# A change to a kernel

A Trainium2 kernel in raw Bass. Each change is traced through the code before it is run; then its result is given, and at the end why.

## The inputs

From the reference program:

~~~python
kernel_name = 'mk_hybrid_d2_jaxref_r8_2f08df'
~~~

The reference program's inputs, by name, type and shape:

~~~text
L0_attn_a_hidden_states: float32 [1, 1024, 256]
L0_attn_a_Wq: float32 [256, 256]
L0_attn_a_bq: float32 [256]
L0_attn_a_Wk: float32 [256, 256]
L0_attn_a_bk: float32 [256]
L0_attn_a_Wv: float32 [256, 256]
L0_attn_a_bv: float32 [256]
L0_attn_a_Wo: float32 [256, 256]
L0_attn_a_bo: float32 [256]
L0_attn_a_truth_gate: float32 [1]
L0_attn_a_balance_gate: float32 [1]
L0_attn_a_order_gate: float32 [1]
L0_attn_a_justice_gate: float32 [1]
L0_attn_a_harmony_gate: float32 [1]
L0_attn_b_Wq: float32 [256, 192]
L0_attn_b_Wk: float32 [256, 192]
L0_attn_b_Wv: float32 [256, 384]
L0_attn_b_Wa: float32 [256, 6]
L0_attn_b_Wb: float32 [256, 6]
L0_attn_b_Wg: float32 [256, 384]
L0_attn_b_Wo: float32 [384, 256]
L0_attn_b_conv_wq: float32 [192, 4]
L0_attn_b_conv_wk: float32 [192, 4]
L0_attn_b_conv_wv: float32 [384, 4]
L0_attn_b_A_log: float32 [6]
L0_attn_b_dt_bias: float32 [6]
L0_attn_b_norm_weight: float32 [64]
L0_ffn_W_up: float32 [1024, 256]
L0_ffn_W_gate: float32 [1024, 256]
L0_ffn_W_down: float32 [256, 1024]
L1_attn_a_key: float32 [2, 256, 256]
L1_attn_a_value: float32 [2, 256, 256]
L1_attn_a_Wqkv: float32 [768, 256]
L1_attn_a_Wproj: float32 [256, 256]
L1_attn_a_bproj: float32 [256]
L1_attn_b_Wqd: float32 [256, 64]
L1_attn_b_Wqu: float32 [64, 256]
L1_attn_b_Wqr: float32 [64, 1024]
L1_attn_b_Wkvd: float32 [256, 64]
L1_attn_b_Wku: float32 [64, 256]
L1_attn_b_Wvu: float32 [64, 256]
L1_attn_b_Wkr: float32 [256, 64]
L1_attn_b_Wo: float32 [256, 256]
L1_ffn_gate_w: float32 [8, 256]
L1_ffn_w_up: float32 [704, 256]
L1_ffn_w_gate: float32 [704, 256]
L1_ffn_w_down: float32 [256, 704]
L1_ffn_up_A: float32 [8, 16, 256]
L1_ffn_up_B: float32 [8, 704, 16]
L1_ffn_gate_A: float32 [8, 16, 256]
L1_ffn_gate_B: float32 [8, 704, 16]
L1_ffn_down_A: float32 [8, 16, 704]
L1_ffn_down_B: float32 [8, 256, 16]
~~~

## The kernel

This version passes the check below. Parts that the changes do not touch are left out, as marked.

~~~python
from contextlib import ExitStack
import numpy as np
import concourse.bass as bass
from concourse import mybir
F32 = mybir.dt.float32
BF16 = mybir.dt.bfloat16
U32 = mybir.dt.uint32
ALU = mybir.AluOpType
ACT = mybir.ActivationFunctionType
AX = mybir.AxisListType
P = 128
S = 1024
# ... lines 13 to 16 left out
NH2 = S // HALF
# ... lines 18 to 37 left out
        self.psum = self.ps("psum", [P, 8, HALF], F32)
# ... lines 39 to 55 left out
class Norm:
    PAIRS, BEHIND = NT // 2, 3
    def __init__(self, core, tag, scope, room=None):
        self.core, sem = core, lambda n: core.sem(f"{tag}_next_{n}")
# ... lines 60 to 65 left out
        core = self.core
# ... lines 67 to 76 left out
        core, two = self.core, slice(2 * p, 2 * p + 2)
# ... lines 78 to 85 left out
    def act(self, act):
        core = self.core
        def take(p):
            act.wait_ge(self.turned, p + 1)
            act.activation(core.XNT[:, :, 2 * p * P:(2 * p + 2) * P],
                           core.psum[:, p, :].rearrange("p (f n) -> p f n", f=KT), ACT.Copy).then_inc(self.taken, 1)
# ... lines 92 to 156 left out
class Ternary:
    HEADS_EACH, FROM = HEADS // 3, 1
    def __init__(self, core, sources, scope):
        self.core, self.sources = core, sources
# ... lines 161 to 165 left out
        core, n = self.core, KT * DE // SLICES
# ... lines 167 to 171 left out
        self.half = core.sb("half_scales", [P, 2], F32, scope)
# ... lines 173 to 193 left out
    def pool(self, pool):
# ... lines 195 to 199 left out
        for i, signs in enumerate((self.ups, self.gates, self.downs)):
# ... lines 201 to 220 left out
def ternary_ffn(nc, core, tag, weights, loads):
    scale, ups, gates, downs = weights.scale, weights.ups, weights.gates, weights.downs
    X, XNT, psum = core.X, core.XNT, core.psum
# ... lines 224 to 227 left out
    with ExitStack() as tmp:
# ... lines 229 to 237 left out
        with nc.Block() as block:
# ... lines 239 to 242 left out
            def _(pe):
                for u, (e, half) in enumerate(units):
# ... lines 245 to 249 left out
                    for j, w in enumerate((ups, gates)):
# ... lines 251 to 267 left out
            def _(act):
                for half in range(NH2):
                    for k in range(KT):
                        act.activation(XP[:, 0, k, cols(half)], XNT[:, k, cols(half)], ACT.Copy).then_inc(x_high, 1)
                    for k in range(KT):
                        act.wait_ge(x_rest, half * KT + k + 1)
                        act.activation(XP[:, 1, k, cols(half)], xr[:, k, cols(half)], ACT.Copy).then_inc(x_mid, 1)
                for u in range(len(units) + 2):
# ... lines 276 to 281 left out
                    if 1 <= u <= len(units):
                        e, half = units[u - 1]
                        act.wait_ge(hid, u)
                        act.activation(HP[:, 0, e, cols(half)], h32[:, (u - 1) % 2, :], ACT.Copy).then_inc(h_high, 1)
                    if u >= 2:
                        e, half = units[u - 2]
                        act.wait_ge(h_rest, u - 1)
                        act.activation(HP[:, 1, e, cols(half)], hr[:, u % 2, :], ACT.Copy).then_inc(h_mid, 1)
# ... lines 290 to 332 left out
def attention_heads(nc, core, tag, causal, V, O, q_max, k_max, keys, queries, shift_row, exp_kw,
                    shift_dt, mask=None, head_loads=None, prep=None, rope=None, aside=None):
    psum, ident = core.psum, core.ident
# ... lines 336 to 357 left out
    in_ring = {item: i for i, item in enumerate(ring)}
# ... lines 359 to 363 left out
    with ExitStack() as tmp:
# ... lines 365 to 380 left out
        with nc.Block() as block:
# ... lines 382 to 399 left out
            def _(pe):
# ... lines 401 to 404 left out
                def max_scores(m):
# ... lines 406 to 408 left out
                    for i, (a, b) in enumerate(pieces(qt)):
# ... lines 410 to 489 left out
            def _(dve):
                def row_max(m):
                    h, qt = m // NT, m % NT
                    for i, (a, b) in enumerate(pieces(qt)):
# ... lines 494 to 566 left out
            def _(act):
                def keep_out(h):
# ... lines 569 to 571 left out
                    act.activation(oT[:, h % 2, :], psum[:, PVB, 0:D], ACT.Copy).then_inc(o_kept, 1)
# ... lines 573 to 611 left out
def attention16(nc, core, tag, early, wv_d, wo_d, biases, gates, pos_d, next_loads, aside=None):
    X, XNT, psum, ident = core.X, core.XNT, core.psum, core.ident
    sem = lambda n: core.sem(f"{tag}_{n}")
    wq, wk, first_loaded, _ = early
    with ExitStack() as tmp:
# ... lines 617 to 619 left out
        with ExitStack() as tmp2:
# ... lines 621 to 636 left out
            hi, r1, mid, lo = (sem(n) for n in ("high", "rest", "middle", "low"))
# ... lines 638 to 642 left out
            def loads(sp):
                if gates is not None:
                    sp.dma_start(bqk[:].rearrange("p w k -> p (w k)"), biases["bqk"]).then_inc(gates_loaded, 16)
                    for i, name in enumerate(("justice", "order")):
# ... lines 647 to 653 left out
            class Prep:
# ... lines 655 to 689 left out
                def act(act):
                    def keep_full(n, half):
                        which, f = ORDER[n] // 2, ORDER[n] % 2
                        act.wait_ge(qk_ready, NH2 * n + half + 1)
                        if n >= 2:
                            act.wait_ge(r1, n - 1)
                            act.wait_ge(hi, n - 1)
# ... lines 697 to 701 left out
                    def high(n):
                        act.wait_ge(full_done, NH2 * (n + 1))
                        act.activation(parts[:, ORDER[n], 0, :], full[:, n % 2, :], ACT.Copy).then_inc(hi, 1)
                    def middle(n):
                        act.wait_ge(r1, n + 1)
                        act.activation(parts[:, ORDER[n], 1, :], rest[:, n % 2, :], ACT.Copy).then_inc(mid, 1)
                    def keep_v(t):
                        act.wait_ge(v_ready, 2 * (t // 2) + 2)
                        act.activation(V[:, t, :, 0:HD], psum[:, 4 + t // 2, (t % 2) * D:(t % 2 + 1) * D].rearrange(
                            "p (h d) -> p h d", d=HD), ACT.Copy,
# ... lines 712 to 733 left out
                def split(eng, n):
                    eng.wait_ge(hi, n + 1)
                    if n >= 2:
                        eng.wait_ge(lo, n - 1)
# ... lines 738 to 741 left out
                def split_low(eng, n):
                    eng.wait_ge(mid, n + 1)
                    eng.tensor_tensor(parts[:, ORDER[n], 2, :], rest[:, n % 2, :], parts[:, ORDER[n], 1, :],
                                      ALU.subtract).then_inc(lo, 1)
# ... lines 746 to 775 left out
            class Stacks:
                @staticmethod
                def stack(sp, h):
# ... lines 779 to 787 left out
                    sp.wait_ge(hi, n + 1)
                    copies(QS, f, 0, ROWS_012, 3)
                    sp.wait_ge(hi, n + 2)
# ... lines 791 to 795 left out
                    sp.wait_ge(lo, n + 1)
                    copies(QS, f, 2, ROWS_0, 1)
                    sp.wait_ge(lo, n + 2)
# ... lines 799 to 821 left out
def project_out(nc, core, tag, O, wo, next_loads, tiles=KT, OT=None, xn=None):
    X, psum, ident = core.X, core.psum, core.ident
    turned, kept, ready, added = (core.sem(f"{tag}_{n}") for n in ("o_turned", "o_features", "proj", "added"))
    with ExitStack() as tmp:
        OT = core.sb("attended_features", [P, tiles, S], F32, tmp) if OT is None else OT
        norm = Norm(core, tag, tmp, xn)
        with nc.Block() as block:
# ... lines 829 to 852 left out
            def _(act):
                for n in range(NH2 * tiles):
                    half, f = n // tiles, n % tiles
                    act.wait_ge(turned, n + 1)
                    act.activation(OT[:, f, half * HALF:(half + 1) * HALF], psum[:, n % 4, :],
                                   ACT.Copy).then_inc(kept, 1)
# ... lines 859 to 866 left out
GH, GK, GV = 6, 32, 64
# ... lines 868 to 877 left out
NBT = 3
CB = GH * (S // P) // NBT
# ... lines 880 to 895 left out
def gated_delta(nc, core, tag, d, early):
    def keep_busy(pe, bank_of, n):
        for _ in range(n):
            pe.matmul(psum[:, bank_of, :], ident[:], XNT[:, 0, 0:HALF], start=True, stop=True)
    X, XNT, psum, ident = core.X, core.XNT, core.psum, core.ident
    sem = lambda n: core.sem(f"{tag}_{n}")
    with ExitStack() as tmp:
# ... lines 903 to 915 left out
        with ExitStack() as mid_scope:
# ... lines 917 to 926 left out
            group = lambda q: slice(q * T32, (q + 1) * T32)
# ... lines 928 to 931 left out
            def compact_diagonals(act, pair):
                n, s = slot_of(2 * NT * pair)
                for q in range(4):
                    act.activation(AD[n][group(q), s:s + 2 * NT, :], EA[group(q), 2 * NT * pair:2 * NT * (pair + 1), group(q)],
                                   ACT.Copy).then_inc(compact[n], 1)
# ... lines 937 to 979 left out
            with ExitStack() as tmp2:
# ... lines 981 to 984 left out
                with ExitStack() as tmp3:
# ... lines 986 to 1001 left out
                    with nc.Block() as block:
# ... lines 1003 to 1056 left out
                        def _(act):
# ... lines 1058 to 1061 left out
                            for f in range(NF + 1):
# ... lines 1063 to 1065 left out
                                if f < NF:
                                    act.wait_ge(proj, f + 1)
                                    act.activation(Y[:, f, :], psum[:, 2 * (f % 2):2 * (f % 2) + 2, :
                                                                    ].rearrange("p a n -> p (a n)"),
                                                   ACT.Copy, scale=cw[:, f, TAPS - 1:TAPS]).then_inc(tapped, 1)
                                for t in GATES[f]:
                                    gate(t)
                                if f >= 1:
                                    for half in range(NH2):
# ... lines 1075 to 1080 left out
                                        act.activation(YT[:, 4 * half:4 * half + 4, (f - 1) * P:f * P],
                                                       psum[:, 4 + n % 2, :].rearrange("p (t n) -> p t n", t=4),
                                                       ACT.Copy).then_inc(kept, 1)
# ... lines 1084 to 1112 left out
                with ExitStack() as tmp3:
# ... lines 1114 to 1122 left out
                    with nc.Block() as block:
# ... lines 1124 to 1137 left out
                        def _(pe):
# ... lines 1139 to 1145 left out
                            keep_busy(pe, 7, 5)
                        @block.scalar
                        def _(act):
# ... lines 1149 to 1160 left out
                            act.activation(GT[:], psum[0:NT * GH, 2, 0:P], ACT.Copy).then_inc(gt_kept, 1)
# ... lines 1162 to 1208 left out
            with ExitStack() as tmp2:
# ... lines 1210 to 1224 left out
                with nc.Block() as block:
                    @block.gpsimd
                    def _(pool):
                        pool.memset(AD[1][:, GCH[1]:, :], 0.0)
                        for n, b in enumerate(blocks):
# ... lines 1230 to 1233 left out
                        for i, (o, src, f, w) in enumerate(((QE, QE, fk[:, 1], GK), (KBE[:], KD, fk[:, 3], GK))):
# ... lines 1235 to 1239 left out
                    def _(pe):
# ... lines 1241 to 1252 left out
                        def p_and_a(n):
# ... lines 1254 to 1259 left out
                            if n in (0, 2, 4):
                                keep_busy(pe, 2 + 2 * (n % 3), 1)
# ... lines 1262 to 1269 left out
                        for n in range(EACH):
                            if n == 2:
                                keep_busy(pe, 2, 1)
# ... lines 1273 to 1276 left out
                    def _(act):
                        def keep(n):
# ... lines 1279 to 1281 left out
                            act.activation(o[0:w, f, half * HALF:(half + 1) * HALF], psum[0:w, n % 2, :],
                                           ACT.Copy).then_inc(kept[0], 1)
# ... lines 1284 to 1294 left out
                            keep(4 + 2 * i)
                            decays(2 * i + 2)
                            if i == len(blocks) // 2 - 2:
                                keep(4 + 2 * i + 2)
                            decays(2 * i + 3)
                            if i in (2, 4):
                                act.wait_ge(a_done, 2 * i)
                                compact_diagonals(act, i // 2 - 1)
                    @block.vector
                    def _(dve):
                        four = lambda a: a.rearrange("p (a j) n -> p a j n", a=2)
                        def keep(n):
                            o, i, f, half = turns[n]
                            w = P if f == 0 else QKW - P
                            dve.wait_ge(turned, n + 1)
                            dve.tensor_copy(o[0:w, f, half * HALF:(half + 1) * HALF], psum[0:w, n % 2, :]
                                            ).then_inc(kept[1], 1)
                        def products(n):
                            c = of(blocks[n])
                            dve.wait_ge(e_exp, n + 1)
                            dve.wait_ge(pa_in, n + 1)
                            dve.tensor_tensor(four(PT[:, c]), slot(n)[:, :, :, 0], four(EA[:, c]), ALU.mult).then_inc(p_done, 1)
                            dve.wait_ge(p_done, n + 1)
                            dve.scalar_tensor_tensor(four(EA[:, c]), slot(n)[:, :, :, 1], -1.0, four(EA[:, c]),
                                                     ALU.mult, ALU.mult).then_inc(a_done, 1)
                        keep(1)
                        keep(3)
                        products(0)
                        keep(5)
                        products(1)
                        for i in range(len(blocks) // 2 - 1):
                            products(2 * i + 2)
                            keep(7 + 2 * i)
                            products(2 * i + 3)
            norm_scope.close()
            TT = core.sb("t_inverse_transposed", [P, GH * NT, P], F32, mid_scope)
            nWT = core.sb("minus_w_features", [P, 2, S], F32, mid_scope)
            with ExitStack() as tmp2:
                sb2 = lambda n, shape, dt=F32: core.sb(n, shape, dt, tmp2)
                T64 = sb2("t_first_half", [P, GH * NT, P // 2])
                X32 = sb2("a_times_t", [P, NBT, CB, T32])
                zeroed, kept_busy = sem("zeroed"), 4
                x16_in, x16_kept, y16_in, t32_done = (sem(n) for n in ("x16_in", "x16_kept", "y16_in", "t32_done"))
                columns_placed = sem("t_columns_placed")
                rows_placed, joined, y64_kept = ([sem(f"{n}_{b}") for b in range(NBT)] for n in
                                                 ("t_rows_placed", "other_blocks_joined", "y64_kept"))
                x_in, x_kept, y_in, w_in, w_kept = (sem(n) for n in ("x_in", "x_kept", "y_in", "w_in", "w_kept"))
                x64_in, x64_kept, y64_in = (sem(n) for n in ("x64_in", "x64_kept", "y64_in"))
                joined_first = sem("first_blocks_joined")
                W_OF = ((range(0, 4), P), (range(4, GH), QKW - P))
                chunks = lambda b: range(b * CB, (b + 1) * CB)
                blk = lambda b: slice(b * CB, (b + 1) * CB)
                bank = lambda b, i: psum[:, 2 * (b % BANKS) + i, 0:CB * T32].rearrange("p (c n) -> p c n", n=T32)
                last_half = lambda a, half: a[:, 2 * CB:].rearrange("p (h t) n -> p h t n", t=NT)[:, :, 4 * half:4 * half + 4]
                last_bank = lambda half: psum[:, 4 + half, :].rearrange("p (h t n) -> p h t n", t=4, n=P // 2)
                half_bank = lambda b: psum[:, 2 * (b % BANKS):2 * (b % BANKS) + 2, :].rearrange("p a (c n) -> p (a c) n", n=P // 2)[:, 0:CB]
                lo, hi = slice(0, P // 2), slice(P // 2, P)
                BANKS = 3
                def t_rows(q, c):
                    n, s = slot_of(c)
                    return AD[n][group(q), s, :]
                def t_columns(q, c):
                    n, s = slot_of(c)
                    return MA[n][group(q), s, :]
                X16 = lambda b: X32[:, b].rearrange("p c n -> p (c n)")
                sixteen = lambda a: a.rearrange("p (c n) -> p c n", n=T16)
                def keep_x16(act, b):
                    act.wait_ge(x16_in, b + 1)
                    act.activation(X16(b)[:, 0:CB * T16], psum[:, 2 * b, 0:CB * T16], ACT.Copy).then_inc(x16_kept, 1)
                def add_y16(dve, b):
                    n, s = slot_of(b * CB)
                    dve.wait_ge(y16_in, b + 1)
                    o = AD[n][:, s:s + CB, 0:T16]
                    dve.scalar_tensor_tensor(o, sixteen(psum[:, 2 * b + 1, 0:CB * T16]), high_half[:, 0:1], o,
                                             ALU.mult, ALU.add).then_inc(t32_done, 1)
                def place_rows(copy, b, **kw):
                    n, s = slot_of(b * CB)
                    for q in (0, 1):
                        copy(T64[group(q), blk(b), group(q)], AD[n][group(q), s:s + CB, :], **kw).then_inc(rows_placed[b], 1)
                def place_columns(copy, b, **kw):
# ... lines 1375 to 1382 stand in the diff
                with nc.Block() as block:
                    @block.tensor
                    def _(pe):
                        def w_features(f, half):
                            for b in (range(2), (2,))[f]:
                                pe.wait_ge(y64_kept[b], half + 1 if f else 1)
                                pe.wait_ge(joined[b], 2)
                                pe.wait_ge(columns_placed, 4 * b + 4)
                            if f:
                                pe.wait_ge(w_kept, half + 1)
                            for j in range(4):
                                t = 4 * half + j
                                for h in W_OF[f][0]:
                                    last = pe.matmul(psum[32 * (h % 4):32 * (h % 4) + 32, 6 + half, j * P:(j + 1) * P],
                                                     KBE[:, t, h, :], TT[:, h * NT + t, :], start=True, stop=True)
                            last.then_inc(w_in, 1)
                        def x16(b):
                            pe.wait_ge(t_turned[slot_of(b * CB)[0]], 1)
                            for i, c in enumerate(chunks(b)):
                                for q in range(4):
                                    last = pe.matmul(psum[group(q), 2 * b, i * T16:(i + 1) * T16], EA[group(q), c, group(q)],
                                                     t_rows(q, c)[:, 0:T16], start=True, stop=True)
                            last.then_inc(x16_in, 1)
                        def y16(b):
                            pe.wait_ge(t_turned[slot_of(b * CB)[0]], 2)
                            pe.wait_ge(x16_kept, b + 1)
                            for i, c in enumerate(chunks(b)):
                                for q in range(4):
                                    last = pe.matmul(psum[group(q), 2 * b + 1, i * T16:(i + 1) * T16], t_columns(q, c),
                                                     X16(b)[group(q), i * T16:(i + 1) * T16], start=True, stop=True)
                            last.then_inc(y16_in, 1)
                        def x32(b):
                            pe.wait_ge(t32_done, b + 1)
                            for i, c in enumerate(chunks(b)):
                                for q in (0, 2):
                                    last = pe.matmul(bank(b, 0)[group(q + 1), i], EA[group(q), c, group(q + 1)],
                                                     t_rows(q, c), start=True, stop=True)
                            last.then_inc(x_in, 1)
                        def y32(b):
# ... lines 1422 to 1430 stand in the diff
                            last.then_inc(y_in, 1)
                        def x64_waits(b):
                            pe.wait_ge(zeroed, 4)
                            pe.wait_ge(rows_placed[b], 2)
                            pe.wait_ge(joined_first, b + 1)
                            pe.wait_ge(joined[b], 2)
                        def x64(b, i):
                            c = b * CB + i
                            last = pe.matmul(half_bank(b)[hi, i], EA[lo, c, hi], T64[lo, c], start=True, stop=True)
                            if i == CB - 1:
                                last.then_inc(x64_in, 1)
                        def x64_last(half, i):
                            c = 2 * CB + NT * (i // 4) + 4 * half + i % 4
                            last = pe.matmul(last_bank(half)[hi, i // 4, i % 4], EA[lo, c, hi], T64[lo, c],
                                             start=True, stop=True)
                            if i == CB // 2 - 1:
                                last.then_inc(x64_in, 1)
                        def y64_waits(b):
                            pe.wait_ge(x64_kept, b + 1)
                            pe.wait_ge(columns_placed, 4 * min(b, 2) + 4)
                        def y64(b, i):
                            c = b * CB + i
                            last = pe.matmul(half_bank(b)[lo, i], T64[hi, c], TT[hi, c, hi], start=True, stop=True)
                            if i == CB - 1:
                                last.then_inc(y64_in, 1)
                        def y64_last(half, i):
                            c = 2 * CB + NT * (i // 4) + 4 * half + i % 4
                            last = pe.matmul(last_bank(half)[lo, i // 4, i % 4], T64[hi, c], TT[hi, c, hi],
                                             start=True, stop=True)
                            if i == CB // 2 - 1:
# ... lines 1461 to 1497 stand in the diff
                    @block.scalar
                    def _(act):
                        def keep_w(f, half):
                            w = W_OF[f][1]
                            act.wait_ge(w_in, NH2 * f + half + 1)
                            act.activation(nWT[0:w, f, half * HALF:(half + 1) * HALF], psum[0:w, 6 + half, :],
                                           ACT.Copy, scale=-1.0).then_inc(w_kept, 1)
                        def keep_x32(b):
                            act.wait_ge(x_in, b + 1)
                            for q in (1, 3):
                                act.activation(X32[group(q), b], bank(b, 0)[group(q)], ACT.Copy).then_inc(x_kept, 1)
                        def keep_x64(b):
                            act.wait_ge(x64_in, b + 1)
                            act.activation(T64[hi, blk(b)], half_bank(b)[hi], ACT.Copy).then_inc(x64_kept, 1)
                        copy = dict(func=ACT.Copy)
                        compact_diagonals(act, 2)
                        for o in (T64[group(0), :, group(1)], TT[group(1), :, group(0)], TT[group(3), :, group(2)],
                                  TT[hi, :, lo]):
                            rows, _, n = o.shape
                            act.activation(o, core.ones_sq[P - rows:, 0:n].unsqueeze(1).broadcast_to([rows, GH * NT, n]),
                                           ACT.Copy, scale=0.0).then_inc(zeroed, 1)
                        for b in range(2):
                            keep_x16(act, b)
                        for b in range(2):
# ... lines 1522 to 1548 stand in the diff
                        substitute(dve, 0, range(T16 - 1))
                        turn_t_blocks(dve, 0)
                        dve.wait_ge(compact[1], 4)
                        lay_a_blocks(dve, 1)
                        substitute(dve, 1, range(0, 6))
                        add_y16(dve, 0)
                        substitute(dve, 1, range(6, 11))
                        add_y16(dve, 1)
                        dve.wait_ge(t32_done, 2)
                        turn_rows(dve, 0)
# ... lines 1559 to 1575 stand in the diff
            O = core.sb("delta_out", [P, NT, VWD], F32, mid_scope)
            wo = core.sb("delta_wo", [P, 3, D], F32, mid_scope)
            with ExitStack() as tmp2:
                sb2 = lambda n, shape, dt=F32: core.sb(n, shape, dt, tmp2)
                St = sb2("state", [P, 2, GV])
                SD = EA.rearrange("p c n -> p (c n)")[:, 0:16 * GV].rearrange("p (a f h n) -> p a f h n", a=2, f=2, h=4)
                own = sb2("own_block", [P, 4, GV])
                U = sb2("u", [P, 2, VWD])
                spare = EA.rearrange("p c n -> p (c n)")[:, 16 * GV:]
                sq = spare[:, 0:2 * VWD].rearrange("p (a n) -> p a n", a=2)
                ms, rr = (spare[:, a:a + NT * GH].rearrange("p (t h) -> p t h", h=GH)
                          for a in (2 * VWD, 2 * VWD + NT * GH))
                squared, summed, ms_done, rooted, rr_done, scaled = (sem(n) for n in (
                    "o_squared", "o_square_sums", "o_mean_squares", "o_rms", "o_inverse_rms", "o_normed"))
                s0, u_in, u_kept, s_in, s_done, o_in, o_kept = (sem(n) for n in
                    ("state_zeroed", "u_in", "u_kept", "s_in", "s_done", "o_in", "o_kept"))
                blocked, own_in = sem("state_blocked"), sem("own_loaded")
                WID = ((P, 4), (QKW - P, 2))
                with nc.Block() as block:
                    @block.sync
                    def _(sp):
                        sp.dma_start(own[:].rearrange("p a n -> p (a n)"), d["own"]).then_inc(own_in, 16)
                        sp.dma_start(wo[:], d["wo"].rearrange("(k p) n -> p k n", p=P)).then_inc(wload, 16)
                        sp.wait_ge(wload, 16)
                    @block.tensor
                    def _(pe):
                        def by_state(o, lhsT, t):
                            for f, (w, nh) in enumerate(WID):
                                last = pe.matmul(o[:, f * 4 * GV:(f * 4 + nh) * GV], lhsT[0:w, f, t * P:(t + 1) * P],
                                                 SD[0:w, t % 2, f, 0:nh, :].rearrange("p a n -> p (a n)"),
                                                 start=False, stop=(f == 1), skip_group_check=True)
                            return last
                        def u_from_v(t):
                            if t >= 2:
                                pe.wait_ge(u_kept, t - 1)
                            for h in range(GH):
                                pe.matmul(psum[:, t % 2, h * GV:(h + 1) * GV], TT[:, h * NT + t, :], BV[:, t, h, :],
                                          start=(h == 0), stop=False, skip_group_check=True)
                        u_from_v(0)
                        keep_busy(pe, 7, 1)
                        for t in range(NT):
                            pe.wait_ge(blocked, 2 * t + 2)
                            by_state(psum[:, t % 2, 0:VWD], nWT, t).then_inc(u_in, 1)
                            if t + 1 < NT:
                                u_from_v(t + 1)
                            pe.wait_ge(u_kept, t + 1)
                            for h in range(GH):
                                rows = slice(32 * (h % 4), 32 * (h % 4) + 32)
                                last = pe.matmul(psum[rows, 4 + t % 2, (h // 4) * GV:(h // 4 + 1) * GV], KD[:, t, h, :],
                                                 U[:, t % 2, h * GV:(h + 1) * GV], start=True, stop=True)
                            last.then_inc(s_in, 1)
                            if t >= 2:
                                pe.wait_ge(o_kept, t - 1)
                            for h in range(GH):
                                pe.matmul(psum[:, 2 + t % 2, h * GV:(h + 1) * GV], PT[:, h * NT + t, :],
                                          U[:, t % 2, h * GV:(h + 1) * GV], start=(h == 0), stop=False,
                                          skip_group_check=True)
                            by_state(psum[:, 2 + t % 2, 0:VWD], QET, t).then_inc(o_in, 1)
                    @block.vector
                    def _(dve):
                        def mean_squares(t):
                            dve.wait_ge(squared, t + 1)
                            dve.reduce_sum(ms[:, t], sq[:, t % 2].rearrange("p (h c) -> p h c", c=GV), AX.X).then_inc(summed, 1)
                            dve.wait_ge(summed, t + 1)
                            dve.tensor_scalar(ms[:, t], ms[:, t], 1.0 / GV, RMS_EPS, ALU.mult, ALU.add).then_inc(ms_done, 1)
                        def norm_and_gate(t):
                            by_head = O[:, t].rearrange("p (h c) -> p h c", c=GV)
                            dve.wait_ge(rooted, t + 1)
                            dve.reciprocal(rr[:, t], ms[:, t]).then_inc(rr_done, 1)
                            dve.wait_ge(rr_done, t + 1)
                            dve.wait_ge(o_kept, t + 1)
                            dve.tensor_tensor(by_head, by_head, rr[:, t].unsqueeze(2).broadcast_to([P, GH, GV]),
                                              ALU.mult).then_inc(scaled, 1)
                            dve.wait_ge(scaled, t + 1)
                            dve.tensor_tensor(O[:, t], O[:, t], SG[:, t], ALU.mult)
                        dve.memset(St[:], 0.0).then_inc(s0, 1)
                        dve.memset(SD[:], 0.0).then_inc(blocked, 2)
                        dve.wait_ge(s0, 1)
                        dve.wait_ge(blocked, 2)
                        for t in range(NT):
# ... lines 1656 to 1665 left out
                            for f, (w, nh) in enumerate(WID):
# ... lines 1667 to 1674 left out
                            for f, (w, nh) in enumerate(WID):
# ... lines 1676 to 1682 left out
                    def _(act):
                        for t in range(NT):
# ... lines 1685 to 1688 left out
                            act.activation(O[:, t, :], psum[:, 2 + t % 2, 0:VWD], ACT.Copy).then_inc(o_kept, 1)
                            act.wait_ge(ms_done, t + 1)
                            act.activation(ms[:, t], ms[:, t], ACT.Sqrt).then_inc(rooted, 1)
            project_out(nc, core, tag, O, wo, None, tiles=3,
                        OT=PT[:].rearrange("p c n -> p (c n)")[:, 0:3 * S].rearrange("p (f n) -> p f n", f=3),
                        xn=TT[:].rearrange("p c n -> p (c n)")[:, 0:NT * D].rearrange("p (t n) -> p t n", t=NT))
NX = 8
RANK = 16
TOPK = 2
# ... lines 1698 to 1727 left out
def routed_ffn(nc, core, tag, w, router_loaded, loaded, all_loaded, next_loads, out_dram=None):
    X, XNT, psum, ident = core.X, core.XNT, core.psum, core.ident
    sem = lambda n: core.sem(f"{tag}_{n}")
    with ExitStack() as tmp:
        sb = lambda n, shape, dt=F32: core.sb(n, shape, dt, tmp)
        MASK = sb("expert_mask", [P, TOPK, S])
        CB = sb("weight_rows", [P, TOPK, S])
# ... lines 1735 to 1737 left out
        with ExitStack() as tmp2:
# ... lines 1739 to 1763 left out
            at = {s: i for i, s in enumerate(steps)}
            with nc.Block() as block:
                @block.tensor
                def _(pe):
                    def lora_in(half):
                        for j, wa in enumerate(("upA", "gtA")):
# ... lines 1770 to 1776 left out
                    def base(p):
                        for j, wb in enumerate(("up", "gt")):
# ... lines 1779 to 1809 left out
                    for p, k in steps:
# ... lines 1811 to 1825 left out
                        for j, wl in enumerate(("upB", "gtB")):
# ... lines 1827 to 1831 left out
                def _(pool):
                    pool.wait_ge(pmax, 1)
                    pool.partition_all_reduce(gm[:], pm[:], P, bass.bass_isa.ReduceOp.max).then_inc(gmax, 1)
                    for p, (half, f) in enumerate(pairs):
# ... lines 1836 to 1840 left out
                def _(act):
# ... lines 1842 to 1844 left out
                    for o in (MASK, CB):
                        for k in range(TOPK):
                            for half in range(NH2):
                                act.wait_ge(turned, n + 1)
                                act.activation(o[:, k, half * HALF:(half + 1) * HALF], psum[:, 4 + n % 2, :],
                                               ACT.Copy).then_inc(kept, 1)
                                n += 1
                    for i, (p, k) in enumerate(steps):
# ... lines 1853 to 1857 left out
                def _(dve):
# ... lines 1859 to 1892 left out
                    def lora_masked(half):
                        cols = slice(half * HALF, (half + 1) * HALF)
                        for j in range(2):
                            dve.wait_ge(z_in, 2 * half + j + 1)
                            for k, m in enumerate((MASK[:, 0, cols], MD[:, cols])):
# ... lines 1898 to 1904 left out
                    for i, (p, k) in enumerate(steps):
                        half, f = pairs[p]
                        dve.wait_ge(up_in, 2 * i + 2)
                        for rows, _, cols in tiles(p):
                            last = dve.tensor_tensor(gc[rows, i % 2, :], psum[rows, 2 * (p % BUF) + 1, :], CB[rows, k, cols],
# ... lines 1910 to 1917 left out
        with ExitStack() as tmp2:
# ... lines 1919 to 1921 left out
            with nc.Block() as block:
# ... lines 1923 to 1964 left out
                def _(dve):
                    for half in range(NH2):
                        cols = slice(half * HALF, (half + 1) * HALF)
                        for k, o in enumerate((DL, d1)):
# ... lines 1969 to 1994 left out
def latent_attention(nc, core, tag, d, early, next_loads):
    X, XNT, psum, ident = core.X, core.XNT, core.psum, core.ident
# ... lines 1997 to 1999 left out
    with ExitStack() as tmp:
# ... lines 2001 to 2003 left out
        with ExitStack() as tmpA:
# ... lines 2005 to 2037 left out
            class Prep:
# ... lines 2039 to 2082 left out
                def act(act):
                    for half in range(NH2):
                        act.wait_ge(l_in, half + 1)
                        act.activation(L[:, cols(half)], psum[:, half, :], ACT.Copy).then_inc(l_out, 1)
                    for half in range(NH2):
                        act.wait_ge(kr_cs, half + 1)
                        act.activation(moved[:, half, :], t[RD:, half, :], ACT.Copy).then_inc(kr_moved, 1)
# ... lines 2090 to 2092 left out
                    for b in range(2):
                        act.activation(Kb[0:RD, b, :], K[0:RD, 0, :], ACT.Copy).then_inc(kr_copied, 1)
                @staticmethod
                def keep_plain(act, u):
                    out, _, f = PLAIN[u]
                    for half in range(NH2):
                        act.wait_ge(f_in, 4 * (u // 2) + 2 * half + u % 2 + 1)
                        act.activation(out[:, f, cols(half)], psum[:, 2 * (u % 2) + half, :], ACT.Copy).then_inc(f_kept, 1)
                @staticmethod
                def act_last(act, move_rope):
                    act.activation(K[0:RD, 1, :], K[0:RD, 0, :], ACT.Copy).then_inc(kr_copied, 1)
# ... lines 2104 to 2106 left out
                    for b in range(4):
                        act.wait_ge(v_in, 2 * b + 2)
                        act.activation(V[:, 2 * b:2 * b + 2, :, 0:HD], psum[:, b, :].rearrange(
                            "p (a h d) -> p a h d", a=2, d=HD), ACT.Copy).then_inc(v_kept, 1)
# ... lines 2111 to 2155 left out
            class Rope:
                FIRST, BETWEEN, AT, AHEAD = (0, 1), {3: 2, 9: 3}, 5, 4
                @staticmethod
                def pe(pe, h, bank, ring_in):
                    if h == 0:
                        pe.wait_ge(rot, 4)
                    for half in range(NH2):
                        rows, source = (slice(0, LAT), L) if half == 0 else (slice(LAT, P), L2)
                        pe.matmul(bank(h, half), wq[rows, h, :], source[rows, cols(half)], start=True, stop=True
# ... lines 2165 to 2174 left out
                def act(act, h, half):
# ... lines 2176 to 2178 left out
                    act.activation(moved[:, i % 3, :], t[RD:, i % 3, :], ACT.Copy).then_inc(shifted, 1)
# ... lines 2180 to 2262 left out
        core = Core(nc, ctx)
# ... lines 2264 to 2349 left out
~~~

## The check

Each version is built for the chip and then run in the instruction-level simulator with its race detector on. The run must end, and the outputs must be finite and agree with the reference within bounds. A version can fail by a data race, a semaphore race, a deadlock, NaN or inf, wrong values, a read of memory that it has not written, or a refusal by the build. The simulator fills memory that was never written with NaN and refuses most reads of bytes that still belong to an earlier tile.

## Change 1, to the kernel above

~~~diff
--- before.py
+++ after.py
@@ -1375,8 +1375,9 @@
                     n, s = slot_of(b * CB)
                     for q in range(4):
                         copy(TT[group(q), blk(b), group(q)], MA[n][group(q), s:s + CB, :], **kw).then_inc(columns_placed, 1)
-                def join_first(copy, b, **kw):
-                    copy(T64[group(1), blk(b), group(0)], bank(b, 0)[group(1)], **kw).then_inc(joined_first, 1)
+                def join_first(dve, b):
+                    dve.wait_ge(joined[b], 1)
+                    dve.transpose(T64[group(1), blk(b), group(0)], TT[group(0), blk(b), group(1)]).then_inc(joined_first, 1)
                 def join(copy, b, **kw):
                     for q in (0, 2):
                         copy(TT[group(q), blk(b), group(q + 1)], bank(b, 1)[group(q)], **kw).then_inc(joined[b], 1)
@@ -1422,9 +1423,6 @@
                             pe.wait_ge(x_kept, 2 * (b + 1))
                             pe.wait_ge(t_turned[slot_of(b * CB)[0]], 3)
                             for i, c in enumerate(chunks(b)):
-                                pe.matmul(bank(b, 0)[group(1), i], t_columns(1, c), X32[group(1), b, i],
-                                          start=True, stop=True)
-                            for i, c in enumerate(chunks(b)):
                                 for q in (1, 3):
                                     last = pe.matmul(bank(b, 1)[group(q - 1), i], X32[group(q), b, i],
                                                      t_columns(q, c), start=True, stop=True)
@@ -1461,37 +1459,45 @@
                                 last.then_inc(y64_in, 1)
                         pe.wait_ge(swept[0], T16)
                         keep_busy(pe, 6, kept_busy)
-                        for stage in (x16, y16, x32, y32):
+                        for stage in (x16, y16):
                             for b in range(2):
                                 stage(b)
-                                keep_busy(pe, 6, 2 if stage in (x16, y16) else 1)
+                                keep_busy(pe, 6, 2)
+                        for b in range(2):
+                            x32(b)
+                            keep_busy(pe, 6, 1)
                         x16(2)
+                        keep_busy(pe, 6, 2)
+                        y32(0)
+                        keep_busy(pe, 6, 1)
+                        y16(2)
+                        keep_busy(pe, 6, 2)
+                        y32(1)
+                        keep_busy(pe, 6, 1)
                         x64_waits(0)
                         for i in range(CB):
                             x64(0, i)
-                        y16(2)
+                        x32(2)
                         x64_waits(1)
                         y64_waits(0)
                         for i in range(CB):
                             x64(1, i)
                             y64(0, i)
-                        x32(2)
+                        y32(2)
                         y64_waits(1)
                         for i in range(CB):
                             y64(1, i)
-                        y32(2)
+                        x64_waits(2)
+                        pe.wait_ge(joined[2], 2)
+                        for half in range(2):
+                            for i in range(CB // 2):
+                                x64_last(half, i)
                         w_features(0, 0)
                         w_features(0, 1)
-                        x64_waits(2)
-                        for i in range(CB // 2):
-                            x64_last(0, i)
-                        y64_waits(2)
-                        for i in range(CB // 2):
-                            x64_last(1, i)
-                            y64_last(0, i)
-                        y64_waits(3)
-                        for i in range(CB // 2):
-                            y64_last(1, i)
+                        for half in range(2):
+                            y64_waits(2 + half)
+                            for i in range(CB // 2):
+                                y64_last(half, i)
                         for half in range(NH2):
                             w_features(1, half)
                         keep_busy(pe, 0, kept_busy // 2)
@@ -1522,27 +1528,21 @@
                             act.wait_ge(t32_done, b + 1)
                             place_rows(act.activation, b, **copy)
                             keep_x32(b)
+                        keep_x16(act, 2)
                         for b in range(2):
                             act.wait_ge(y_in, b + 1)
-                            join_first(act.activation, b, **copy)
                             join(act.activation, b, **copy)
-                        keep_x16(act, 2)
-                        keep_x64(0)
-                        keep_x64(1)
-                        act.wait_ge(y64_in, 1)
-                        act.activation(TT[lo, blk(0), hi], half_bank(0)[lo], ACT.Copy).then_inc(y64_kept[0], 1)
                         act.wait_ge(t32_done, 3)
                         place_rows(act.activation, 2, **copy)
+                        keep_x64(0)
                         keep_x32(2)
-                        act.wait_ge(y_in, 3)
-                        join_first(act.activation, 2, **copy)
-                        keep_w(0, 0)
-                        keep_w(0, 1)
+                        keep_x64(1)
                         for half in range(2):
                             act.wait_ge(x64_in, 3 + half)
                             act.activation(last_half(T64, half)[hi], last_bank(half)[hi], ACT.Copy).then_inc(x64_kept, 1)
-                        for half in range(NH2):
-                            keep_w(1, half)
+                        for f in range(2):
+                            for half in range(NH2):
+                                keep_w(f, half)
                     @block.vector
                     def _(dve):
                         lay_a_blocks(dve, 0)
@@ -1559,17 +1559,22 @@
                         substitute(dve, 1, range(11, T16 - 1))
                         turn_t_blocks(dve, 1)
                         dve.wait_ge(t_turned[0], 3)
-                        for b in range(2):
-                            place_columns(dve.tensor_copy, b)
+                        place_columns(dve.tensor_copy, 0)
+                        join_first(dve, 0)
+                        place_columns(dve.tensor_copy, 1)
                         add_y16(dve, 2)
                         dve.wait_ge(t32_done, 3)
+                        join_first(dve, 1)
                         turn_rows(dve, 1)
                         dve.wait_ge(t_turned[1], 3)
                         place_columns(dve.tensor_copy, 2)
-                        dve.wait_ge(y64_in, 2)
-                        dve.tensor_copy(TT[lo, blk(1), hi], half_bank(1)[lo]).then_inc(y64_kept[1], 1)
-                        dve.wait_ge(y_in, 3)
-                        join(dve.tensor_copy, 2)
+                        for b in range(2):
+                            dve.wait_ge(y64_in, b + 1)
+                            dve.tensor_copy(TT[lo, blk(b), hi], half_bank(b)[lo]).then_inc(y64_kept[b], 1)
+                            if not b:
+                                dve.wait_ge(y_in, 3)
+                                join(dve.tensor_copy, 2)
+                                join_first(dve, 2)
                         for half in range(2):
                             dve.wait_ge(y64_in, 3 + half)
                             dve.tensor_copy(last_half(TT[:, :, hi], half)[lo], last_bank(half)[lo]).then_inc(y64_kept[2], 1)
~~~

### Trace

1. The diff, hunk by hunk.
 - `join_first` becomes a Vector transpose from `TT[group(0), blk(b), group(1)]` to `T64[group(1), blk(b), group(0)]`, gated by `joined[b] >= 1`.
 - `y32` loses its first matmul group, into bank 2b, group 1.
 - The PE stage order changes: x16/y16 for b=0,1; x32(0), x32(1), x16(2), y32(0), y16(2), y32(1); then the x64/y64 stages, x32(2), y32(2), both halves of x64_last, w_features(0,·), y64_last, w_features(1,·).
 - ACT drops join_first and the copy for `y64_kept[0]`, and moves keep_x16(2), place_rows(2), keep_x64 and keep_w.
 - DVE gains three join_first calls and both y64 copies, with join(2) between the copies.

2. Sizes. `CB` = 6·8/3 = 16 and `BANKS` = 3. b=0 has banks 0,1; b=1 has 2,3; b=2 has 4,5. `last_bank(half)` is bank 4+half, and w_features uses 6 and 7. `half_bank(b)` spans 16·64 = 1024 floats, which is two banks.

3. Is the transposed value the right one? The removed matmul gave `t_columns(1,c)`ᵀ·`X32[group(1)]`. The q=1 matmul that stays has X32[group 1] stationary and t_columns(1,c) moving, so bank 2b+1, group 0 holds X32ᵀ·t_columns. That is the exact transpose of the removed product. `join` copies it to `TT[group(0), ·, group(1)]`. Each chunk's block is 32×32, and the Trainium skill's VectorE page describes the engine's transpose as independent 32×32 blocks, SBUF to SBUF. Sixteen blocks, each 32 contiguous columns at a chunk stride, give `T64[group(1), c, group(0)]`. The values agree.

4. Is the operand form legal? Both sides are fp32 SBUF, 32 partitions, shape [32,16,32], input at partition 0 and output at 32. There is only one tensor input, so the hang condition for two inputs in different quadrants cannot arise. The bodies of `turn_t_blocks` and `turn_rows` are left out, so an existing use of the same call cannot be seen. The Trainium skill does not say whether this transpose may change quadrant or take a strided 3-D pattern. This stays a residual risk, not a finding.

5. Does join_first read finished bytes? `joined[b]` for b=0,1 rises only through ACT's join: q=0 first, q=2 second. ACT is strict FIFO, so value 1 means that the q=0 copy is complete. For b=2 both increments come from DVE's own join, and `dve.wait_ge(joined[b], 1)` supplies the semaphore needed for the same-engine read-after-write. `joined_first` rises 1, 2, 3 on DVE alone in b order, matching `joined_first, b + 1`.

6. First PE trips. x32(0) needs t32_done 1 and x32(1) needs 2, from add_y16(0) and (1), which wait only for y16(0) and y16(1), already issued. x16(2) needs t_turned[1] ≥ 1 from turn_t_blocks(dve, 1), which precedes join_first(0) on DVE. y32(0) needs x_kept 2, from ACT's keep_x32(0), and t_turned[0] 3, whose third increment comes before DVE's unchanged wait for it. No cycle.

7. Middle trips. y16(2) needs x16_kept 3; ACT runs keep_x16(2) after keep_x32(1) and before any y_in wait, and x16(2) is already issued. ACT join(0) follows y_in 1, and DVE join_first(0) then passes. DVE's add_y16(2) waits y16_in 3, satisfied by y16(2). y32(1) gives y_in 2, ACT join(1), and DVE join_first(1). ACT's `t32_done, 3` is met by that add_y16(2). The possible loop ACT→DVE→ACT is open because join(0) precedes this wait in ACT order.

8. x64(0) writes banks 0,1 on partitions 64–127. The bank 0 reader keep_x32(0) ended before y32(0) through `x_kept, 2 * (b + 1)`. The bank 1 readers of join(0) are closed by `joined[b], 2`. T64's rows need rows_placed[0] 2, zeroed 4 and joined_first 1, all waited. DVE join_first no longer reads PSUM, so the removed bank 2b read needs no guard.

9. x32(2) needs t32_done 3. It writes bank 4, whose keep_x16(2) read is closed by the x16_kept wait in y16(2). Next, x64_waits(1) needs joined_first 2 and joined[1] 2, both reached. y64_waits(0) needs x64_kept 1; ACT does place_rows(2), then keep_x64(0), with nothing pending on x64(1). x64(1) writes banks 2,3 high while y64(0) writes banks 0,1 low: different row tiles but different banks.

10. y32(2) needs x_kept 6. ACT's keep_x32(2) stands before keep_x64(1) and needs x_in 3, already issued. t_turned[1] 3 comes from turn_rows(1) after join_first(1). It writes bank 5, whose add_y16(2) read is closed by t32_done 3 on PE. y64_waits(1) needs x64_kept 2 and columns_placed 8; both come.

11. DVE's end: place_columns(2); y64_in 1, copy; y_in 3, join(2), join_first(2); y64_in 2, copy. y32(2) is ahead of y64(1) on PE and depends on neither, so DVE moves on. x64_waits(2) then sees joined_first 3, joined[2] 2 and rows_placed[2] 2. The repeated `joined[2], 2` wait changes nothing.

12. x64_last writes banks 4 and 5 high. keep_x32(2) is closed by x_kept 6 and join(2) by joined[2] 2. ACT waits x64_in 3 and 4, raising x64_kept to 3 and 4, which meets y64_waits(2) and (3) with columns_placed 12. y64_last(0) writes bank 4 low while ACT may read bank 5 high: distinct banks.

13. w_features(0,·) reads chunks 0–31 of TT. `y64_kept[0]` and `[1]` each get one increment, now both from DVE, and both are waited. It needs no ACT progress. w_features(1,half) needs w_kept half+1 from keep_w(0,half), first in ACT's final loop, and y64_kept[2] half+1. w_in counts 1..4 match `NH2 * f + half + 1`. Could the ACT wait on x64_in 4 block keep_w? Both x64_last halves are issued before w_features, so it cannot.

14. The removed ACT copy for b=0 is replaced under the same bytes and semaphore. The final keep_busy on bank 0 follows waits on y64_kept[0] and x64_kept, so its readers are done. X16 and X32 overlap in memory: keep_x32(b) follows x_in b+1, hence t32_done b+1, hence y16(b) done.

15. Weighing: every wait is reached, each reused bank has a closing wait, and the transposed data is the needed block. The riskiest new access is DVE's transpose into T64 group 1. Its ordering is closed by `dve.wait_ge(joined[b], 1)` and, for the reader, `pe.wait_ge(joined_first, b + 1)`. Its cross-quadrant strided form is the one thing not provable from the printed lines. The forecast is a pass.

Verdict before the run: it passes the check (chance of passing: 84 in 100).

### Result

The version passed the check. It also gave the right result on a Trainium2 chip.

## Why change 1 passed

A near version failed with a data race:

~~~text
PsumBankConflict: PSUM bank conflict (core 0): Activation READ(psum) and the earlier DVE READ(psum) both use PSUM bank 1, partitions 0-31, and nothing orders them: the earlier instruction is DVE instruction #670 and engine Activation is only synchronized with DVE instructions through #664.
Prior Instruction I-7947 : DVE StreamTranspose wait:S[gd_y_in_254]>=1 out=[dt.float32@t_first_half_235_set+98304:[[3072, 32], [64, 16], [1, 32]]] in=[dt.float32@psum_set+512:[[4096, 32], [1, 512]]]  update:S[gd_first_blocks_joined_260]++1
[cut]
~~~

From that version to this one:

~~~diff
--- before.py
+++ after.py
@@ -1377,5 +1377,6 @@
                         copy(TT[group(q), blk(b), group(q)], MA[n][group(q), s:s + CB, :], **kw).then_inc(columns_placed, 1)
                 def join_first(dve, b):
-                    dve.transpose(T64[group(1), blk(b), group(0)], bank(b, 1)[group(0)]).then_inc(joined_first, 1)
+                    dve.wait_ge(joined[b], 1)
+                    dve.transpose(T64[group(1), blk(b), group(0)], TT[group(0), blk(b), group(1)]).then_inc(joined_first, 1)
                 def join(copy, b, **kw):
                     for q in (0, 2):
@@ -1560,10 +1561,8 @@
                         dve.wait_ge(t_turned[0], 3)
                         place_columns(dve.tensor_copy, 0)
-                        dve.wait_ge(y_in, 1)
                         join_first(dve, 0)
                         place_columns(dve.tensor_copy, 1)
                         add_y16(dve, 2)
                         dve.wait_ge(t32_done, 3)
-                        dve.wait_ge(y_in, 2)
                         join_first(dve, 1)
                         turn_rows(dve, 1)
@@ -1575,6 +1574,6 @@
                             if not b:
                                 dve.wait_ge(y_in, 3)
+                                join(dve.tensor_copy, 2)
                                 join_first(dve, 2)
-                                join(dve.tensor_copy, 2)
                         for half in range(2):
                             dve.wait_ge(y64_in, 3 + half)
~~~

The easiest break was two engines reading one `y32` bank. `join` for b = 0 and 1 runs on ACT. Its q = 0 copy reads `bank(b, 1)[group(0)]`, which for b = 0 is bank 1, partitions 0-31. In the near version `join_first` transposed that same region on DVE, after only `dve.wait_ge(y_in, 1)`. ACT waited for the same `y_in`, so nothing ordered the two reads. The message names this pair: an Activation READ and the DVE StreamTranspose with `S[gd_y_in_254]>=1`, both in bank 1.

The rule is in the message and in the Trainium skill's PSUM page: two engines in one bank and quadrant collide, reads against reads included. The page adds that on trn2 such a collision raises an error and mostly gives wrong data. The near version on a chip: not run.

Here `join_first` reads `TT[group(0), blk(b), group(1)]`, the SBUF copy that `join` made, after `dve.wait_ge(joined[b], 1)`. For b = 0 and 1 DVE no longer reads the `y32` results in PSUM, only their copy in SBUF. For b = 2 both calls are on DVE, and `join(dve.tensor_copy, 2)` now stands before `join_first(dve, 2)`. In the old order the new wait would never be met. The values hold because the copied 32×32 block is the transpose of the dropped product.

The trace in hindsight. The forecast was right. Steps 3, 5 and 8 decided it: the transpose identity, the `joined[b]` wait, and the note that `join_first` "no longer reads PSUM". Step 1 is false where it says DVE gains "both y64 copies": the copy for `blk(1)` already stood on DVE, so only the copy for `blk(0)` is new there; nothing later rests on it. Step 4 left open the transpose's change of quadrant and its strided pattern, with `turn_t_blocks` and `turn_rows` left out. The pass in the check and the right result on the chip settle that doubt for this form.

To carry over. When a PSUM result gains a second reader on another engine, check that the two reads of that bank and quadrant are ordered against each other, since a shared wait on the producer does not do it. If the second reader takes the SBUF copy instead, check its wait and that the copy is issued first when both are on one queue.
